# A change to a kernel

A Trainium2 kernel in Tile for eight cores. Each change is traced through the code before it is run; then its result is given, and at the end why.

## The inputs

From the reference program:

~~~python
kernel_name = 'mk_seq_preln_d1_jaxref_r4_206d28'
~~~

The reference program's inputs, by name, type and shape, before any split over the cores:

~~~text
L0_attn_x: bfloat16 [8, 1024, 256]
L0_attn_Wqkv: bfloat16 [256, 768]
L0_attn_Wo: bfloat16 [256, 256]
L0_attn_bo: bfloat16 [256]
L0_ffn_cn_w1: bfloat16 [256, 256]
L0_ffn_cn_b1: bfloat16 [256]
L0_ffn_cn_w2: bfloat16 [256, 128]
L0_ffn_cn_b2: bfloat16 [128]
L0_ffn_cn_w3: bfloat16 [128, 64]
L0_ffn_cn_b3: bfloat16 [64]
L0_ffn_cn_w4: bfloat16 [64, 1]
L0_ffn_cn_b4: bfloat16 [1]
L0_ffn_gc_w1: bfloat16 [256, 128]
L0_ffn_gc_b1: bfloat16 [128]
L0_ffn_gc_w2: bfloat16 [128, 64]
L0_ffn_gc_b2: bfloat16 [64]
L0_ffn_gc_w3: bfloat16 [64, 1]
L0_ffn_gc_b3: bfloat16 [1]
L0_ffn_adaptive_range: bfloat16 [1]
~~~

## The kernel

This version passes the check below.

~~~python
from contextlib import ExitStack
import ml_dtypes
import numpy as np
from concourse import mybir
from concourse.kernels.custom_comms.mesh import tile_mesh_allgather_device
BF = mybir.dt.bfloat16
F32 = mybir.dt.float32
ACT = mybir.ActivationFunctionType
ALU = mybir.AluOpType
T, C, H, D = 1024, 256, 16, 16
G = 4
EPS = 1e-5
def input_shard_spec():
    return {"L0_attn_x": (("core_a", "core_b", "hbm"), None, None)}
def _constants():
    half = D // 2
    inv = 1.0 / 10000.0 ** (np.arange(half, dtype=np.float64) / half)
    ang = np.arange(T, dtype=np.float64)[None, :] * inv[:, None]
    cos = np.repeat(np.cos(ang), 2, axis=0)
    sin = np.repeat(np.sin(ang), 2, axis=0)
    sin[0::2] *= -1.0
    trig = np.tile(np.concatenate([cos, sin], axis=0), (4, 1))
    fold = np.zeros((128, 128))
    for r in range(128):
        for c in range(128):
            if r // 32 == c // 32 and r % 16 == c % 16:
                fold[r, c] = 1.0
    bf = ml_dtypes.bfloat16
    return trig.astype(bf), fold.astype(bf), np.eye(128).astype(bf)
def kernel(tc, ins, outs):
    nc = tc.nc
    out = outs[0]
    trig_np, fold_np, eye_np = _constants()
    trig_d = nc.inline_tensor(trig_np, name="c_trig")
    fold_d = nc.inline_tensor(fold_np, name="c_fold")
    eye_d = nc.inline_tensor(eye_np, name="c_eye")
    I = {k.replace("L0_", ""): v for k, v in ins.items()}
    with (
        tc.sbuf_pool(name="const", bufs=1) as cp,
        tc.sbuf_pool(name="work", bufs=3) as wp,
        tc.psum_pool(name="ps", bufs=1) as pp,
        ExitStack() as stack,
    ):
        sp = stack.enter_context(tc.psum_pool(name="scores", bufs=3))
        nc.scalar.preload_act_table_set("natural_log_exp_and_others")
        xv = I["attn_x"][0].rearrange("(t p) c -> p t c", p=128)
        x = cp.tile([128, 8, C], BF, name="x")
        nc.sync.dma_start(out=x[:, 0:4, :], in_=xv[:, 0:4, :])
        wqkv = cp.tile([128, 2, 768], BF, name="wqkv")
        nc.scalar.dma_start(out=wqkv[:], in_=I["attn_Wqkv"][:, :].rearrange("(k p) n -> p k n", p=128))
        eye = cp.tile([128, 128], BF, name="eye")
        nc.sync.dma_start(out=eye[:], in_=eye_d[:, :])
        trig = cp.tile([128, T], BF, name="trig")
        nc.scalar.dma_start(out=trig[:], in_=trig_d[:, :])
        fold = cp.tile([128, 128], BF, name="fold")
        nc.sync.dma_start(out=fold[:], in_=fold_d[:, :])
        nc.sync.dma_start(out=x[:, 4:8, :], in_=xv[:, 4:8, :])
        def load(key, shape, view):
            t = cp.tile(shape, BF, name="w_" + key)
            nc.sync.dma_start(out=t[:], in_=view)
            return t
        wo = load("wo", [128, 2, C], I["attn_Wo"][:, :].rearrange("(k p) n -> p k n", p=128))
        w1 = load("w1", [128, 2, C], I["ffn_cn_w1"][:, :].rearrange("(k p) n -> p k n", p=128))
        w2 = load("w2", [128, 2, 128], I["ffn_cn_w2"][:, :].rearrange("(k p) n -> p k n", p=128))
        w3 = load("w3", [128, 64], I["ffn_cn_w3"][:, :])
        w4 = cp.tile([128, 2], BF, name="w4")
        nc.gpsimd.memset(w4[:], 0.0)
        b3 = cp.tile([128, 1], BF, name="b3")
        for j in range(2):
            nc.sync.dma_start(out=w4[64 * j : 64 * j + 64, j : j + 1], in_=I["ffn_cn_w4"][:, :])
            nc.sync.dma_start(
                out=b3[64 * j : 64 * j + 64, :], in_=I["ffn_cn_b3"][:].rearrange("(p o) -> p o", o=1)
            )
        b1 = load("b1", [128, 2], I["ffn_cn_b1"][:].rearrange("(k p) -> p k", p=128))
        b2 = load("b2", [128, 1], I["ffn_cn_b2"][:].rearrange("(p o) -> p o", o=1))
        b4 = load("b4", [128, 1], I["ffn_cn_b4"][:].partition_broadcast(128))
        g1 = load("g1", [128, 2, 128], I["ffn_gc_w1"][:, :].rearrange("(k p) n -> p k n", p=128))
        g2 = load("g2", [128, 64], I["ffn_gc_w2"][:, :])
        g3 = load("g3", [64, 1], I["ffn_gc_w3"][:, :])
        gb1 = load("gb1", [128, 1], I["ffn_gc_b1"][:].rearrange("(p o) -> p o", o=1))
        gb2 = load("gb2", [64, 1], I["ffn_gc_b2"][:].rearrange("(p o) -> p o", o=1))
        gb3 = load("gb3", [128, 1], I["ffn_gc_b3"][:].partition_broadcast(128))
        ar = load("ar", [128, 1], I["ffn_adaptive_range"][:].partition_broadcast(128))
        bo = load("bo", [128, C], I["attn_bo"][:].partition_broadcast(128))
        wq = cp.tile([128, 2, H, 32], BF, name="wq")
        wk = cp.tile([128, 2, H, 32], BF, name="wk")
        for dst, off, eng in ((wk, 256, nc.vector), (wq, 0, nc.gpsimd)):
            src = wqkv[:, :, off : off + 256]
            for k in range(2):
                s4 = src[:, k, :].rearrange("p (h d) -> p h d", d=16)
                eng.tensor_copy(dst[:, k, :, 0:16], s4)
                s5 = src[:, k, :].rearrange("p (h i two) -> p h i two", i=8, two=2)
                d5 = dst[:, k, :, 16:32].rearrange("p h (i two) -> p h i two", two=2)
                eng.tensor_copy(d5[:, :, :, 0], s5[:, :, :, 1])
                eng.tensor_copy(d5[:, :, :, 1], s5[:, :, :, 0])
        V = cp.tile([128, 8, H, 32], BF, name="V")
        nc.gpsimd.memset(V[:, :, :, 16:32], 1.0)
        xn = cp.tile([128, 8, C], BF, name="xn")
        xnT = cp.tile([128, 2, T], BF, name="xnT")
        Qa = cp.tile([128, G, T], BF, name="Qa")
        Ka = cp.tile([128, G, T], BF, name="Ka")
        Kr = cp.tile([128, G, T], BF, name="Kr")
        On = cp.tile([128, 8, C], BF, name="On")
        OT = cp.tile([128, 2, T], BF, name="OT")
        xb = cp.tile([128, 8, C], F32, name="xb")
        x1 = cp.tile([128, 8, C], F32, name="x1")
        x0 = cp.tile([128, 8, C], BF, name="x0")
        x0T = cp.tile([128, 2, T], BF, name="x0T")
        j0 = cp.tile([128, 8, C], BF, name="j0")
        AB = cp.tile([128, 8, 2 * C], BF, name="AB")
        ones = cp.tile([128, 1], BF, name="ones")
        nc.gpsimd.memset(ones[:], 1.0 / T)
        eps = cp.tile([128, 1], F32, name="eps")
        nc.gpsimd.memset(eps[:], EPS)
        vcopy = nc.vector.tensor_copy
        def ln_stats(src, t0, n):
            mv = wp.tile([128, n, 2], F32, name="bnmv", bufs=3)
            for i in range(n):
                st = wp.tile([128, 6], F32, name="bnst", bufs=3)
                nc.vector.bn_stats(st[:], src[:, t0 + i, :])
                nc.vector.bn_aggr(mv[:, i, :], st[:])
            return mv
        def ln_apply(src, dst, t0, n, mv):
            r = wp.tile([128, n], F32, name="rstd", bufs=3)
            nc.scalar.activation(r[:], mv[:, :, 1], ACT.Ln, bias=eps[:])
            nc.scalar.activation(r[:], r[:], ACT.Exp, scale=-0.5)
            for i in range(n):
                nc.vector.tensor_scalar(
                    dst[:, t0 + i, :], src[:, t0 + i, :], mv[:, i, 0:1], r[:, i : i + 1], ALU.subtract, ALU.mult
                )
        def misc(shape, dt, name):
            return pp.tile(shape, dt, name=name, tag="misc", bufs=1)
        def transposes(src, dstT, t0, n, eng):
            ps = misc([128, 2, n, 128], BF, "tp")
            for i in range(n):
                for k in range(2):
                    nc.tensor.transpose(ps[:, k, i, :], src[:, t0 + i, k * 128 : (k + 1) * 128], eye[:])
            eng(dstT[:, :, t0 * 128 : (t0 + n) * 128], ps[:].rearrange("p k a b -> p k (a b)"))
        def project(w, dst, g, qt, ps):
            sl = slice(qt * 512, (qt + 1) * 512)
            for k in range(2):
                nc.tensor.matmul(
                    ps, w[:, k, 4 * g : 4 * g + 4, :].rearrange("p h d -> p (h d)"), xnT[:, k, sl],
                    start=(k == 0), stop=(k == 1),
                )
            nc.vector.tensor_tensor(dst[:, g, sl], ps, trig[:, sl], ALU.mult)
        def folded(g, qt, ps, eng):
            sl = slice(qt * 512, (qt + 1) * 512)
            nc.tensor.matmul(ps, fold[:], Ka[:, g, sl], start=True, stop=True)
            eng(Kr[:, g, sl], ps)
        def values(t, n, ps, eng):
            for j in range(n):
                for k in range(2):
                    nc.tensor.matmul(
                        ps[:, j, :], xnT[:, k, (t + j) * 128 : (t + j + 1) * 128], wqkv[:, k, 512:768],
                        start=(k == 0), stop=(k == 1),
                    )
            eng(V[:, t : t + n, :, 0:16], ps.rearrange("p j (h d) -> p j h d", d=16))
        def f_q(g, qt):
            return lambda: project(wq, Qa, g, qt, misc([128, 512], F32, "qp")[:])
        def f_k(g, qt):
            return lambda: project(wk, Ka, g, qt, misc([128, 512], F32, "kp")[:])
        def f_fold(g, qt):
            return lambda: folded(g, qt, misc([128, 512], F32, "kfp")[:], vcopy)
        def f_v(t):
            return lambda: values(t, 2, misc([128, 2, C], F32, "vp")[:], vcopy)
        def units(qt):
            d = 4 * qt
            u = [[(kb, 0, 512, 0)] for kb in range(d)]
            return u + [[(d, 0, 512, 0)], [(d + 1, 128, 384, 0), (d + 3, 384, 128, 384)], [(d + 2, 256, 256, 0)]]
        steps = [(g, qt, u, i) for g in range(G) for qt in range(2) for i, u in enumerate(units(qt))]
        Ps, Os = {}, {}
        def scores(s, pair):
            g, qt, unit, _ = steps[s]
            S = sp.tile([128, 2, 512], F32, name="S", tag="S", bufs=3)
            P = wp.tile([128, 2, 512], BF, name="P", bufs=8)
            Ps[s, pair] = P
            for kb, c0, w, off in unit:
                for j in range(2):
                    r = 32 * (2 * pair + j)
                    nc.tensor.matmul(
                        S[:, j, off : off + w],
                        Kr[r : r + 32, g, kb * 128 : (kb + 1) * 128],
                        Qa[r : r + 32, g, qt * 512 + c0 : qt * 512 + 512],
                        start=True, stop=True, skip_group_check=True,
                    )
            width = sum(u[2] for u in unit)
            nc.scalar.activation(P[:, :, 0:width], S[:, :, 0:width], ACT.Exp, scale=D**-0.5)
            for kb, c0, w, off in unit:
                if kb >= 4 * qt:
                    blk = P[:, :, off : off + 128]
                    nc.gpsimd.affine_select(
                        blk, blk, pattern=[[0, 2], [1, 128]], compare_op=ALU.is_ge, fill=0.0,
                        base=0, channel_multiplier=-1,
                    )
        def weighted(s):
            g, qt, unit, i = steps[s]
            if i == 0:
                Os[g, qt] = pp.tile([128, 512], F32, name="O", tag="O", bufs=1)
            O = Os[g, qt]
            n = len(units(qt))
            for kb, c0, w, off in unit:
                for pair in range(2):
                    P = Ps[s, pair]
                    for j in range(2):
                        h = 2 * pair + j
                        nc.tensor.matmul(
                            O[32 * h : 32 * h + 32, c0:512], V[:, kb, 4 * g + h, :], P[:, j, off : off + w],
                            start=(i == 0), stop=(i == n - 1), skip_group_check=True,
                            tile_position=(0, 32 * h),
                        )
            return i == n - 1
        def normalize(g, t, osb, n):
            ps = misc([128, n, 4, 32], BF, "ot")
            for i in range(n):
                nc.tensor.transpose(
                    ps[:, i, :, :].rearrange("p h d -> p (h d)"), osb[:, i * 128 : (i + 1) * 128], eye[:]
                )
            rec = wp.tile([128, n, 4, 1], F32, name="rec", bufs=2)
            nc.vector.reciprocal(rec[:], ps[:, :, :, 16:17])
            nc.vector.tensor_tensor(
                On[:, t : t + n, 64 * g : 64 * g + 64].rearrange("p t (h d) -> p t h d", d=16),
                ps[:, :, :, 0:16], rec[:].to_broadcast([128, n, 4, 16]), ALU.mult,
            )
        def flip(k, t, n, eng):
            ps = misc([128, n, 128], BF, "flip")
            for i in range(n):
                nc.tensor.transpose(ps[:, i, :], On[:, t + i, k * 128 : (k + 1) * 128], eye[:])
            eng(OT[:, k, t * 128 : (t + n) * 128], ps[:].rearrange("p a b -> p (a b)"))
        def finish_group(g, qt):
            osb = wp.tile([128, 512], BF, name="osb", bufs=2)
            vcopy(osb[:], Os[g, qt][:])
            queue.insert(0, (None, lambda: normalize(g, 4 * qt, osb, 4)))
            if g % 2:
                queue.insert(2, (None, lambda: flip(g // 2, 4 * qt, 4, vcopy)))
        def out_proj(t, ks, dst):
            ps = misc([128, 2, C], F32, "yp")
            for j in range(2):
                for k in ks:
                    nc.tensor.matmul(
                        ps[:, j, :], OT[:, k, (t + j) * 128 : (t + j + 1) * 128], wo[:, k, :],
                        start=(k == ks[0]), stop=(k == ks[-1]),
                    )
            nc.vector.tensor_tensor(dst[:, t : t + 2, :], ps[:], xb[:, t : t + 2, :], ALU.add)
        def twist(t):
            q = [x0[:, t : t + 2, 64 * m : 64 * m + 64] for m in range(4)]
            z = [j0[:, t : t + 2, 64 * m : 64 * m + 64] for m in range(4)]
            nc.gpsimd.tensor_copy(z[0], q[2])
            nc.gpsimd.tensor_scalar(z[1], q[3], -1.0, None, ALU.mult)
            nc.gpsimd.tensor_scalar(z[2], q[0], -1.0, None, ALU.mult)
            nc.gpsimd.tensor_copy(z[3], q[1])
        def f_ab(t, eng):
            def go():
                ps = misc([128, 2 * C], F32, "abp")
                for k in range(2):
                    nc.tensor.matmul(
                        ps[:], x0T[:, k, t * 128 : (t + 1) * 128], wAB[:, k, :], start=(k == 0), stop=(k == 1)
                    )
                eng(AB[:, t, :], ps[:])
            return go
        gparts = []
        def gsum(t0):
            ps = misc([128, 2], F32, "gm")
            for t in range(t0, t0 + 4):
                for k in range(2):
                    nc.tensor.matmul(
                        ps[:, k : k + 1], x0[:, t, k * 128 : (k + 1) * 128], ones[:],
                        start=(t == t0 and k == 0), stop=(t == t0 + 3), skip_group_check=True,
                    )
            s = cp.tile([128, 2], F32, name=f"gs{t0}")
            nc.vector.tensor_copy(s[:], ps[:])
            gparts.append(s)
        mvs = {}
        def f_post0():
            def stats(t):
                out_proj(t, [0, 1], x1)
                mvs[t] = ln_stats(x1, t, 2)
            def apply(t):
                ln_apply(x1, x0, t, 2, mvs[t])
                twist(t)
            fs = [lambda: stats(0), lambda: stats(2), lambda: out_proj(4, [0], xb), lambda: apply(0)]
            fs += [lambda: out_proj(6, [0], xb), lambda: apply(2)]
            fs += [lambda: transposes(x0, x0T, 0, 4, vcopy), lambda: gsum(0)]
            return fs + [f_ab(t, vcopy) for t in range(4)]
        mv = ln_stats(x, 0, 4)
        ln_apply(x, xn, 0, 4, mv)
        transposes(xn, xnT, 0, 4, nc.scalar.copy)
        ps = sp.tile([128, 2, 512], F32, name="kq0", tag="S", bufs=3)
        project(wk, Ka, 0, 0, ps[:, 0, :])
        project(wq, Qa, 0, 0, ps[:, 1, :])
        ps = sp.tile([128, 4, C], F32, name="v0", tag="S", bufs=3)
        folded(0, 0, misc([128, 512], F32, "kf0")[:], nc.scalar.copy)
        values(0, 4, ps[:], nc.scalar.copy)
        mv = ln_stats(x, 4, 4)
        ln_apply(x, xn, 4, 4, mv)
        sgn = cp.tile([128, 1], F32, name="sgn")
        nc.gpsimd.memset(sgn[0:64, :], 1.0)
        nc.gpsimd.memset(sgn[64:128, :], -1.0)
        wAB = cp.tile([128, 2, 2 * C], BF, name="wAB")
        for k in range(2):
            nc.gpsimd.tensor_copy(wAB[:, k, 0:C], w1[:, k, :])
        nc.gpsimd.tensor_scalar(wAB[:, 0, C:], w1[:, 1, :], sgn[:], -1.0, ALU.mult, ALU.mult)
        nc.gpsimd.tensor_scalar(wAB[:, 1, C:], w1[:, 0, :], sgn[:], None, ALU.mult)
        for t in range(8):
            nc.gpsimd.tensor_tensor(xb[:, t, :], x[:, t, :], bo[:], ALU.add)
        queue = [("X", lambda: transposes(xn, xnT, 4, 4, vcopy)), (("Q", 0, 1), f_q(0, 1))]
        queue += [(("K", 0, 1), f_k(0, 1)), (("K", 0, 1), f_fold(0, 1)), (("V", 1), f_v(4)), (("V", 1), f_v(6))]
        for g in range(1, G):
            for qt in range(2):
                queue += [(("K", g, qt), f_k(g, qt)), (("Q", g, qt), f_q(g, qt)), (("K", g, qt), f_fold(g, qt))]
        def pop():
            if queue:
                queue.pop(0)[1]()
        def need(key):
            while any(k == key for k, _ in queue):
                pop()
        def ready(s):
            g, qt, unit, i = steps[s]
            need(("Q", g, qt))
            if unit[0][0] >= 4 * qt:
                need(("K", g, qt))
        N = len(steps)
        with tc.manual_schedule(engines={mybir.EngineType.PE, mybir.EngineType.Activation}):
            scores(0, 0)
            scores(0, 1)
            for s in range(N + 1):
                if s + 1 < N:
                    ready(s + 1)
                    scores(s + 1, 0)
                    scores(s + 1, 1)
                if s >= 1:
                    g, qt, unit, _ = steps[s - 1]
                    if qt == 1 and unit[0][0] >= 4:
                        need(("V", 1))
                    if weighted(s - 1):
                        if (g, qt) != (G - 1, 1):
                            finish_group(g, qt)
                        if (g, qt) == (G - 1, 0):
                            queue += [(None, f) for f in f_post0()]
                if s < N:
                    pop()
                    if s < 3 or s >= N - 7:
                        pop()
            while queue:
                pop()
            g, qt = G - 1, 1
            osb = wp.tile([128, 512], BF, name="osb", bufs=2)
            for c0 in (0, 256):
                vcopy(osb[:, c0 : c0 + 256], Os[g, qt][:, c0 : c0 + 256])
            for t in (4, 6):
                normalize(g, t, osb[:, (t - 4) * 128 : (t - 2) * 128], 2)
            for t in (4, 6):
                flip(1, t, 2, nc.scalar.copy)
            for t in (4, 6):
                out_proj(t, [1], x1)
                mvs[t] = ln_stats(x1, t, 2)
            for t in (4, 6):
                ln_apply(x1, x0, t, 2, mvs[t])
            nc.scalar.preload_act_table_set("gelu_and_others")
            for t in (4, 6):
                transposes(x0, x0T, t, 2, nc.scalar.copy)
                twist(t)
            gsum(4)
        stack.close()
        fp = stack.enter_context(tc.psum_pool(name="ffn", bufs=3, reuse_waits="tile"))
        g3r = cp.tile([64, 128], BF, name="g3r")
        nc.gpsimd.tensor_copy(g3r[:], g3[:].to_broadcast([64, 128]))
        b4h = cp.tile([128, 1], F32, name="b4h")
        nc.gpsimd.tensor_scalar(b4h[:], b4[:], 0.5, None, ALU.mult)
        gb3h = cp.tile([128, 1], F32, name="gb3h")
        nc.gpsimd.tensor_scalar(gb3h[:], gb3[:], 0.5, None, ALU.mult)
        c3 = cp.tile([128, 1], F32, name="c3")
        nc.gpsimd.tensor_scalar(c3[:], ar[:], 0.3, None, ALU.mult)
        c7 = cp.tile([128, 1], F32, name="c7")
        nc.gpsimd.tensor_scalar(c7[:], ar[:], 0.7, None, ALU.mult)
        mine = cp.tile([128, 8, C], BF, name="mine")
        cA = cp.tile([128, 1], F32, name="cA")
        state = {}
        def global_net():
            gm = wp.tile([128, 2], BF, name="gmean")
            nc.vector.tensor_tensor(gm[:], gparts[0][:], gparts[1][:], ALU.add)
            ps = misc([128, 1], F32, "gh1")
            for k in range(2):
                nc.tensor.matmul(ps[:], g1[:, k, :], gm[:, k : k + 1], start=(k == 0), stop=(k == 1))
            gh1 = wp.tile([128, 1], BF, name="gh1s")
            nc.scalar.activation(gh1[:], ps[:], ACT.Gelu, bias=gb1[:])
            ps = misc([64, 1], F32, "gh2")
            nc.tensor.matmul(ps[:], g2[:], gh1[:], start=True, stop=True)
            gh2 = wp.tile([64, 1], BF, name="gh2s")
            nc.scalar.activation(gh2[:], ps[:], ACT.Gelu, bias=gb2[:])
            ps = misc([128, 1], F32, "gh3")
            nc.tensor.matmul(ps[:], g3r[:], gh2[:], start=True, stop=True)
            thg = wp.tile([128, 1], F32, name="thg")
            nc.scalar.activation(thg[:], ps[:], ACT.Tanh, bias=gb3h[:], scale=0.5)
            nc.vector.tensor_scalar(cA[:], thg[:], c7[:], 0.1, ALU.mult, ALU.add)
        def net(c, cyc):
            sl = slice(c * 256, (c + 1) * 256)
            ps = fp.tile([128, 2, 256], F32, name="h1p", tag="h1", bufs=3)
            h1 = wp.tile([128, 2, 256], BF, name="h1", bufs=4)
            for m in range(2):
                if cyc == 0:
                    for k in range(2):
                        nc.tensor.matmul(
                            ps[:, m, :], w1[:, k, m * 128 : (m + 1) * 128], x0T[:, k, sl], start=(k == 0), stop=(k == 1)
                        )
                else:
                    for i in range(2):
                        dst = ps[:, m, i * 128 : (i + 1) * 128]
                        da, db = state[c, "diag"][i]
                        nc.tensor.matmul(
                            dst, AB[:, 2 * c + i, m * 128 : (m + 1) * 128], da, start=True, stop=False,
                            skip_group_check=True,
                        )
                        nc.tensor.matmul(
                            dst, AB[:, 2 * c + i, C + m * 128 : C + (m + 1) * 128], db, start=False, stop=True,
                            skip_group_check=True,
                        )
                nc.scalar.activation(h1[:, m, :], ps[:, m, :], ACT.Gelu, bias=b1[:, m : m + 1])
            ps = fp.tile([128, 512], F32, name="hz", tag="hz", bufs=3)
            for k in range(2):
                nc.tensor.matmul(ps[:, 0:256], w2[:, k, :], h1[:, k, :], start=(k == 0), stop=(k == 1))
            h2 = wp.tile([128, 256], BF, name="h2", bufs=4)
            nc.scalar.activation(h2[:], ps[:, 0:256], ACT.Gelu, bias=b2[:])
            for i in range(2):
                nc.tensor.matmul(
                    ps[64 * i : 64 * i + 64, 256:384], w3[:], h2[:, i * 128 : (i + 1) * 128], start=True, stop=True,
                    skip_group_check=True, tile_position=(0, 64 * i),
                )
            h3 = wp.tile([128, 128], BF, name="h3", bufs=4)
            nc.scalar.activation(h3[:], ps[:, 256:384], ACT.Gelu, bias=b3[:])
            nc.tensor.matmul(ps[:, 384:386], h3[:], w4[:], start=True, stop=True, skip_group_check=True)
            th = wp.tile([128, 2], F32, name="th", bufs=8)
            nc.scalar.activation(th[:], ps[:, 384:386], ACT.Tanh, bias=b4h[:], scale=0.5)
            state[c, "th"] = th
        def small(name):
            return wp.tile([128, 2], F32, name=name, bufs=8)
        def update(c, cyc):
            cn = small("cn")
            nc.vector.tensor_scalar(cn[:], state[c, "th"][:], c3[:], cA[:], ALU.mult, ALU.add)
            if cyc == 0:
                a, b = None, cn
            else:
                a0, b0 = state[c, "ab"]
                a, b, t = small("a"), small("b"), small("t")
                nc.vector.tensor_tensor(t[:], cn[:], b0[:], ALU.mult)
                if a0 is None:
                    nc.vector.tensor_tensor(b[:], cn[:], b0[:], ALU.add)
                    nc.vector.tensor_scalar(a[:], t[:], -1.0, 1.0, ALU.mult, ALU.add)
                else:
                    nc.vector.tensor_tensor(a[:], a0[:], t[:], ALU.subtract)
                    nc.vector.tensor_tensor(t[:], cn[:], a0[:], ALU.mult)
                    nc.vector.tensor_tensor(b[:], b0[:], t[:], ALU.add)
            state[c, "ab"] = (a, b)
            if cyc < 2:
                ds = []
                for i in range(2):
                    dd = []
                    for v in (a, b):
                        if v is None:
                            dd.append(eye[:])
                            continue
                        d = wp.tile([128, 128], BF, name="diag", bufs=16)
                        nc.vector.tensor_scalar(d[:], eye[:], v[:, i : i + 1], None, ALU.mult)
                        dd.append(d[:])
                    ds.append(dd)
                state[c, "diag"] = ds
            else:
                for i in range(2):
                    t = 2 * c + i
                    t1 = wp.tile([128, C], F32, name="t1")
                    nc.vector.scalar_tensor_tensor(
                        t1[:], x0[:, t, :], a[:, i : i + 1], x1[:, t, :], ALU.mult, ALU.add
                    )
                    nc.vector.scalar_tensor_tensor(
                        mine[:, t, :], j0[:, t, :], b[:, i : i + 1], t1[:], ALU.mult, ALU.add
                    )
        net(0, 0)
        net(1, 0)
        global_net()
        for cyc in range(3):
            for c in range(4):
                if cyc or c > 1:
                    net(c, cyc)
                if cyc == 0 and c == 2:
                    for t in range(4, 8):
                        f_ab(t, vcopy)()
                update(c, cyc)
        every = cp.tile([128, 8, 8 * C], BF, name="every")
        tile_mesh_allgather_device(
            tc, every[:], mine[:].rearrange("p t c -> p (t c)"), "R p f -> S p R f", replica_groups=[list(range(8))]
        )
        for r in range(8):
            eng = nc.sync if r % 2 else nc.scalar
            eng.dma_start(
                out=out[r].rearrange("(t p) c -> p t c", p=128),
                in_=every[:, r, :].rearrange("p (t c) -> p t c", c=C),
            )
~~~

## The check

Each version is built for the chip and then run in the instruction-level simulator with its race detector on. The run must end, and the outputs must be finite and agree with the reference within bounds. A version can fail by a data race, a semaphore race, a deadlock, NaN or inf, wrong values, a read of memory that it has not written, or a refusal by the build. The simulator fills memory that was never written with NaN and refuses most reads of bytes that still belong to an earlier tile. Tile gives a tile its slot at its first write; tiles of one tag take their slots in the order in which the code first writes them, while other ready work may be reordered; a deadlock over slots is found when the kernel is built.

## Change 1, to the kernel above

~~~diff
--- before.py
+++ after.py
@@ -84,15 +84,14 @@
         bo = load("bo", [128, C], I["attn_bo"][:].partition_broadcast(128))
         wq = cp.tile([128, 2, H, 32], BF, name="wq")
         wk = cp.tile([128, 2, H, 32], BF, name="wk")
-        for dst, off, eng in ((wk, 256, nc.vector), (wq, 0, nc.gpsimd)):
+        for dst, off, copy in ((wk, 256, nc.scalar.copy), (wq, 0, nc.gpsimd.tensor_copy)):
             src = wqkv[:, :, off : off + 256]
             for k in range(2):
-                s4 = src[:, k, :].rearrange("p (h d) -> p h d", d=16)
-                eng.tensor_copy(dst[:, k, :, 0:16], s4)
+                copy(dst[:, k, :, 0:16], src[:, k, :].rearrange("p (h d) -> p h d", d=16))
                 s5 = src[:, k, :].rearrange("p (h i two) -> p h i two", i=8, two=2)
                 d5 = dst[:, k, :, 16:32].rearrange("p h (i two) -> p h i two", two=2)
-                eng.tensor_copy(d5[:, :, :, 0], s5[:, :, :, 1])
-                eng.tensor_copy(d5[:, :, :, 1], s5[:, :, :, 0])
+                copy(d5[:, :, :, 0], s5[:, :, :, 1])
+                copy(d5[:, :, :, 1], s5[:, :, :, 0])
         V = cp.tile([128, 8, H, 32], BF, name="V")
         nc.gpsimd.memset(V[:, :, :, 16:32], 1.0)
         xn = cp.tile([128, 8, C], BF, name="xn")
@@ -128,8 +127,27 @@
                 nc.vector.tensor_scalar(
                     dst[:, t0 + i, :], src[:, t0 + i, :], mv[:, i, 0:1], r[:, i : i + 1], ALU.subtract, ALU.mult
                 )
+        misc_from = [(pp, "misc", 1)]
+        I32 = mybir.dt.int32
+        def ln_newton(src, dst, t0, n, mv):
+            v = wp.tile([128, n], F32, name="nv", bufs=3)
+            nc.vector.tensor_scalar(v[:], mv[:, :, 1], EPS, None, ALU.add)
+            y = wp.tile([128, n], F32, name="ny", bufs=3)
+            nc.vector.tensor_scalar(y[:].bitcast(I32), v[:].bitcast(I32), 1, None, ALU.logical_shift_right)
+            nc.vector.tensor_scalar(y[:].bitcast(I32), y[:].bitcast(I32), -1, 0x5F3759DF, ALU.mult, ALU.add)
+            t = wp.tile([128, n], F32, name="nt", bufs=3)
+            for _ in range(3):
+                nc.vector.tensor_tensor(t[:], y[:], y[:], ALU.mult)
+                nc.vector.tensor_tensor(t[:], t[:], v[:], ALU.mult)
+                nc.vector.tensor_scalar(t[:], t[:], -0.5, 1.5, ALU.mult, ALU.add)
+                nc.vector.tensor_tensor(y[:], y[:], t[:], ALU.mult)
+            for i in range(n):
+                nc.vector.tensor_scalar(
+                    dst[:, t0 + i, :], src[:, t0 + i, :], mv[:, i, 0:1], y[:, i : i + 1], ALU.subtract, ALU.mult
+                )
         def misc(shape, dt, name):
-            return pp.tile(shape, dt, name=name, tag="misc", bufs=1)
+            pool, tag, bufs = misc_from[0]
+            return pool.tile(shape, dt, name=name, tag=tag, bufs=bufs)
         def transposes(src, dstT, t0, n, eng):
             ps = misc([128, 2, n, 128], BF, "tp")
             for i in range(n):
@@ -168,7 +186,8 @@
             d = 4 * qt
             u = [[(kb, 0, 512, 0)] for kb in range(d)]
             return u + [[(d, 0, 512, 0)], [(d + 1, 128, 384, 0), (d + 3, 384, 128, 384)], [(d + 2, 256, 256, 0)]]
-        steps = [(g, qt, u, i) for g in range(G) for qt in range(2) for i, u in enumerate(units(qt))]
+        order = [(0, 0), (1, 0), (0, 1), (2, 0), (3, 0), (1, 1), (2, 1), (3, 1)]
+        steps = [(g, qt, u, i) for g, qt in order for i, u in enumerate(units(qt))]
         Ps, Os = {}, {}
         def scores(s, pair):
             g, qt, unit, _ = steps[s]
@@ -282,17 +301,15 @@
             fs += [lambda: out_proj(6, [0], xb), lambda: apply(2)]
             fs += [lambda: transposes(x0, x0T, 0, 4, vcopy), lambda: gsum(0)]
             return fs + [f_ab(t, vcopy) for t in range(4)]
-        mv = ln_stats(x, 0, 4)
-        ln_apply(x, xn, 0, 4, mv)
+        for t in (0, 2):
+            ln_apply(x, xn, t, 2, ln_stats(x, t, 2))
         transposes(xn, xnT, 0, 4, nc.scalar.copy)
         ps = sp.tile([128, 2, 512], F32, name="kq0", tag="S", bufs=3)
         project(wk, Ka, 0, 0, ps[:, 0, :])
         project(wq, Qa, 0, 0, ps[:, 1, :])
-        ps = sp.tile([128, 4, C], F32, name="v0", tag="S", bufs=3)
         folded(0, 0, misc([128, 512], F32, "kf0")[:], nc.scalar.copy)
-        values(0, 4, ps[:], nc.scalar.copy)
-        mv = ln_stats(x, 4, 4)
-        ln_apply(x, xn, 4, 4, mv)
+        for t in (4, 6):
+            ln_apply(x, xn, t, 2, ln_stats(x, t, 2))
         sgn = cp.tile([128, 1], F32, name="sgn")
         nc.gpsimd.memset(sgn[0:64, :], 1.0)
         nc.gpsimd.memset(sgn[64:128, :], -1.0)
@@ -303,66 +320,6 @@
         nc.gpsimd.tensor_scalar(wAB[:, 1, C:], w1[:, 0, :], sgn[:], None, ALU.mult)
         for t in range(8):
             nc.gpsimd.tensor_tensor(xb[:, t, :], x[:, t, :], bo[:], ALU.add)
-        queue = [("X", lambda: transposes(xn, xnT, 4, 4, vcopy)), (("Q", 0, 1), f_q(0, 1))]
-        queue += [(("K", 0, 1), f_k(0, 1)), (("K", 0, 1), f_fold(0, 1)), (("V", 1), f_v(4)), (("V", 1), f_v(6))]
-        for g in range(1, G):
-            for qt in range(2):
-                queue += [(("K", g, qt), f_k(g, qt)), (("Q", g, qt), f_q(g, qt)), (("K", g, qt), f_fold(g, qt))]
-        def pop():
-            if queue:
-                queue.pop(0)[1]()
-        def need(key):
-            while any(k == key for k, _ in queue):
-                pop()
-        def ready(s):
-            g, qt, unit, i = steps[s]
-            need(("Q", g, qt))
-            if unit[0][0] >= 4 * qt:
-                need(("K", g, qt))
-        N = len(steps)
-        with tc.manual_schedule(engines={mybir.EngineType.PE, mybir.EngineType.Activation}):
-            scores(0, 0)
-            scores(0, 1)
-            for s in range(N + 1):
-                if s + 1 < N:
-                    ready(s + 1)
-                    scores(s + 1, 0)
-                    scores(s + 1, 1)
-                if s >= 1:
-                    g, qt, unit, _ = steps[s - 1]
-                    if qt == 1 and unit[0][0] >= 4:
-                        need(("V", 1))
-                    if weighted(s - 1):
-                        if (g, qt) != (G - 1, 1):
-                            finish_group(g, qt)
-                        if (g, qt) == (G - 1, 0):
-                            queue += [(None, f) for f in f_post0()]
-                if s < N:
-                    pop()
-                    if s < 3 or s >= N - 7:
-                        pop()
-            while queue:
-                pop()
-            g, qt = G - 1, 1
-            osb = wp.tile([128, 512], BF, name="osb", bufs=2)
-            for c0 in (0, 256):
-                vcopy(osb[:, c0 : c0 + 256], Os[g, qt][:, c0 : c0 + 256])
-            for t in (4, 6):
-                normalize(g, t, osb[:, (t - 4) * 128 : (t - 2) * 128], 2)
-            for t in (4, 6):
-                flip(1, t, 2, nc.scalar.copy)
-            for t in (4, 6):
-                out_proj(t, [1], x1)
-                mvs[t] = ln_stats(x1, t, 2)
-            for t in (4, 6):
-                ln_apply(x1, x0, t, 2, mvs[t])
-            nc.scalar.preload_act_table_set("gelu_and_others")
-            for t in (4, 6):
-                transposes(x0, x0T, t, 2, nc.scalar.copy)
-                twist(t)
-            gsum(4)
-        stack.close()
-        fp = stack.enter_context(tc.psum_pool(name="ffn", bufs=3, reuse_waits="tile"))
         g3r = cp.tile([64, 128], BF, name="g3r")
         nc.gpsimd.tensor_copy(g3r[:], g3[:].to_broadcast([64, 128]))
         b4h = cp.tile([128, 1], F32, name="b4h")
@@ -375,7 +332,6 @@
         nc.gpsimd.tensor_scalar(c7[:], ar[:], 0.7, None, ALU.mult)
         mine = cp.tile([128, 8, C], BF, name="mine")
         cA = cp.tile([128, 1], F32, name="cA")
-        state = {}
         def global_net():
             gm = wp.tile([128, 2], BF, name="gmean")
             nc.vector.tensor_tensor(gm[:], gparts[0][:], gparts[1][:], ALU.add)
@@ -394,97 +350,193 @@
             nc.scalar.activation(thg[:], ps[:], ACT.Tanh, bias=gb3h[:], scale=0.5)
             nc.vector.tensor_scalar(cA[:], thg[:], c7[:], 0.1, ALU.mult, ALU.add)
         def net(c, cyc):
-            sl = slice(c * 256, (c + 1) * 256)
-            ps = fp.tile([128, 2, 256], F32, name="h1p", tag="h1", bufs=3)
-            h1 = wp.tile([128, 2, 256], BF, name="h1", bufs=4)
+            t0 = 4 * c
+            sl = slice(c * 512, (c + 1) * 512)
+            h1 = wp.tile([128, 2, 512], BF, name="h1", bufs=3)
             for m in range(2):
+                ps = fp.tile([128, 512], F32, name="h1p", tag="f", bufs=6)
                 if cyc == 0:
                     for k in range(2):
                         nc.tensor.matmul(
-                            ps[:, m, :], w1[:, k, m * 128 : (m + 1) * 128], x0T[:, k, sl], start=(k == 0), stop=(k == 1)
+                            ps[:], w1[:, k, m * 128 : (m + 1) * 128], x0T[:, k, sl], start=(k == 0), stop=(k == 1)
                         )
                 else:
-                    for i in range(2):
-                        dst = ps[:, m, i * 128 : (i + 1) * 128]
-                        da, db = state[c, "diag"][i]
-                        nc.tensor.matmul(
-                            dst, AB[:, 2 * c + i, m * 128 : (m + 1) * 128], da, start=True, stop=False,
-                            skip_group_check=True,
-                        )
-                        nc.tensor.matmul(
-                            dst, AB[:, 2 * c + i, C + m * 128 : C + (m + 1) * 128], db, start=False, stop=True,
-                            skip_group_check=True,
-                        )
-                nc.scalar.activation(h1[:, m, :], ps[:, m, :], ACT.Gelu, bias=b1[:, m : m + 1])
-            ps = fp.tile([128, 512], F32, name="hz", tag="hz", bufs=3)
+                    for i in range(4):
+                        for q, d in enumerate(state[c, "diag"][i]):
+                            nc.tensor.matmul(
+                                ps[:, i * 128 : (i + 1) * 128],
+                                AB[:, t0 + i, q * C + m * 128 : q * C + (m + 1) * 128], d,
+                                start=(q == 0), stop=(q == 1), skip_group_check=True,
+                            )
+                nc.scalar.activation(h1[:, m, :], ps[:], ACT.Gelu, bias=b1[:, m : m + 1])
+            yield
+            ps = fp.tile([128, 512], F32, name="h2p", tag="f", bufs=6)
             for k in range(2):
-                nc.tensor.matmul(ps[:, 0:256], w2[:, k, :], h1[:, k, :], start=(k == 0), stop=(k == 1))
-            h2 = wp.tile([128, 256], BF, name="h2", bufs=4)
-            nc.scalar.activation(h2[:], ps[:, 0:256], ACT.Gelu, bias=b2[:])
+                nc.tensor.matmul(ps[:], w2[:, k, :], h1[:, k, :], start=(k == 0), stop=(k == 1))
+            h2 = wp.tile([128, 512], BF, name="h2", bufs=3)
+            nc.scalar.activation(h2[:], ps[:], ACT.Gelu, bias=b2[:])
+            yield
+            ps = fp.tile([128, 260], F32, name="h3p", tag="f", bufs=6)
+            for j in range(2):
+                nc.tensor.matmul(
+                    ps[64 * j : 64 * j + 64, 0:256], w3[:], h2[:, j * 256 : (j + 1) * 256], start=True, stop=True,
+                    skip_group_check=True, tile_position=(0, 64 * j),
+                )
+            h3 = wp.tile([128, 256], BF, name="h3", bufs=3)
+            nc.scalar.activation(h3[:], ps[:, 0:256], ACT.Gelu, bias=b3[:])
+            yield
             for i in range(2):
                 nc.tensor.matmul(
-                    ps[64 * i : 64 * i + 64, 256:384], w3[:], h2[:, i * 128 : (i + 1) * 128], start=True, stop=True,
-                    skip_group_check=True, tile_position=(0, 64 * i),
-                )
-            h3 = wp.tile([128, 128], BF, name="h3", bufs=4)
-            nc.scalar.activation(h3[:], ps[:, 256:384], ACT.Gelu, bias=b3[:])
-            nc.tensor.matmul(ps[:, 384:386], h3[:], w4[:], start=True, stop=True, skip_group_check=True)
-            th = wp.tile([128, 2], F32, name="th", bufs=8)
-            nc.scalar.activation(th[:], ps[:, 384:386], ACT.Tanh, bias=b4h[:], scale=0.5)
+                    ps[:, 256 + i : 260 : 2], h3[:, i * 128 : (i + 1) * 128], w4[:], start=True, stop=True,
+                    skip_group_check=True,
+                )
+            th = wp.tile([128, 4], F32, name="th", bufs=4)
+            nc.scalar.activation(th[:], ps[:, 256:260], ACT.Tanh, bias=b4h[:], scale=0.5)
             state[c, "th"] = th
         def small(name):
-            return wp.tile([128, 2], F32, name=name, bufs=8)
+            return wp.tile([128, 4], F32, name=name, bufs=4)
         def update(c, cyc):
             cn = small("cn")
             nc.vector.tensor_scalar(cn[:], state[c, "th"][:], c3[:], cA[:], ALU.mult, ALU.add)
+            if cyc == 2:
+                for i in range(4):
+                    base, js = state[c, "pre"][i]
+                    nc.vector.scalar_tensor_tensor(
+                        mine[:, 4 * c + i, :], js[:], cn[:, i : i + 1], base[:], ALU.mult, ALU.add
+                    )
+                return
             if cyc == 0:
-                a, b = None, cn
+                state[c, "c1"] = cn
+                vs = (None, cn)
             else:
-                a0, b0 = state[c, "ab"]
+                c1 = state[c, "c1"]
                 a, b, t = small("a"), small("b"), small("t")
-                nc.vector.tensor_tensor(t[:], cn[:], b0[:], ALU.mult)
-                if a0 is None:
-                    nc.vector.tensor_tensor(b[:], cn[:], b0[:], ALU.add)
-                    nc.vector.tensor_scalar(a[:], t[:], -1.0, 1.0, ALU.mult, ALU.add)
-                else:
-                    nc.vector.tensor_tensor(a[:], a0[:], t[:], ALU.subtract)
-                    nc.vector.tensor_tensor(t[:], cn[:], a0[:], ALU.mult)
-                    nc.vector.tensor_tensor(b[:], b0[:], t[:], ALU.add)
-            state[c, "ab"] = (a, b)
-            if cyc < 2:
-                ds = []
-                for i in range(2):
-                    dd = []
-                    for v in (a, b):
-                        if v is None:
-                            dd.append(eye[:])
-                            continue
-                        d = wp.tile([128, 128], BF, name="diag", bufs=16)
-                        nc.vector.tensor_scalar(d[:], eye[:], v[:, i : i + 1], None, ALU.mult)
-                        dd.append(d[:])
-                    ds.append(dd)
-                state[c, "diag"] = ds
-            else:
-                for i in range(2):
-                    t = 2 * c + i
-                    t1 = wp.tile([128, C], F32, name="t1")
-                    nc.vector.scalar_tensor_tensor(
-                        t1[:], x0[:, t, :], a[:, i : i + 1], x1[:, t, :], ALU.mult, ALU.add
-                    )
-                    nc.vector.scalar_tensor_tensor(
-                        mine[:, t, :], j0[:, t, :], b[:, i : i + 1], t1[:], ALU.mult, ALU.add
-                    )
-        net(0, 0)
-        net(1, 0)
+                nc.vector.tensor_tensor(t[:], cn[:], c1[:], ALU.mult)
+                nc.vector.tensor_tensor(b[:], cn[:], c1[:], ALU.add)
+                nc.vector.tensor_scalar(a[:], t[:], -1.0, 1.0, ALU.mult, ALU.add)
+                vs = state[c, "ab"] = (a, b)
+            ds = []
+            for i in range(4):
+                dd = []
+                for v in vs:
+                    if v is None:
+                        dd.append(eye[:])
+                        continue
+                    d = wp.tile([128, 128], BF, name="diag", bufs=16)
+                    nc.vector.tensor_scalar(d[:], eye[:], v[:, i : i + 1], None, ALU.mult)
+                    dd.append(d[:])
+                ds.append(dd)
+            state[c, "diag"] = ds
+        def prefinal(c):
+            a, b = state[c, "ab"]
+            state[c, "pre"] = []
+            for i in range(4):
+                t = 4 * c + i
+                base = wp.tile([128, C], F32, name="base", bufs=8)
+                js = wp.tile([128, C], F32, name="js", bufs=8)
+                u = wp.tile([128, C], F32, name="u", bufs=4)
+                nc.gpsimd.tensor_scalar(u[:], x0[:, t, :], b[:, i : i + 1], None, ALU.mult)
+                nc.vector.scalar_tensor_tensor(
+                    base[:], x0[:, t, :], a[:, i : i + 1], x1[:, t, :], ALU.mult, ALU.add
+                )
+                nc.vector.scalar_tensor_tensor(
+                    base[:], j0[:, t, :], b[:, i : i + 1], base[:], ALU.mult, ALU.add
+                )
+                nc.vector.scalar_tensor_tensor(js[:], j0[:, t, :], a[:, i : i + 1], u[:], ALU.mult, ALU.subtract)
+                state[c, "pre"].append((base, js))
+        def f_v0():
+            values(0, 4, sp.tile([128, 4, C], F32, name="v0", tag="S", bufs=3)[:], vcopy)
+        def f_group(g, qt):
+            return [(("K", g, qt), f_k(g, qt)), (("K", g, qt), f_fold(g, qt)), (("Q", g, qt), f_q(g, qt))]
+        queue = [("V0", f_v0)] + f_group(1, 0)
+        queue += [("X", lambda: transposes(xn, xnT, 4, 4, vcopy)), (("Q", 0, 1), f_q(0, 1))]
+        queue += [(("K", 0, 1), f_k(0, 1)), (("K", 0, 1), f_fold(0, 1)), ("V1", f_v(4)), ("V1", f_v(6))]
+        for g, qt in order[3:]:
+            queue += f_group(g, qt)
+        def pop(i=0):
+            if queue:
+                queue.pop(i)[1]()
+        def need(key):
+            while True:
+                hit = [i for i, (k, _) in enumerate(queue) if k == key]
+                if not hit:
+                    return
+                pop(hit[0])
+        def ready(s):
+            g, qt, unit, i = steps[s]
+            if qt == 1:
+                need("X")
+            need(("Q", g, qt))
+            if qt == 0 or unit[0][0] >= 4:
+                need(("K", g, qt))
+        N = len(steps)
+        with tc.manual_schedule(engines={mybir.EngineType.PE, mybir.EngineType.Activation}):
+            scores(0, 0)
+            scores(0, 1)
+            for s in range(N + 1):
+                if s + 1 < N:
+                    ready(s + 1)
+                    scores(s + 1, 0)
+                    scores(s + 1, 1)
+                if s >= 1:
+                    g, qt, unit, _ = steps[s - 1]
+                    need("V0")
+                    if qt == 1 and unit[0][0] >= 4:
+                        need("V1")
+                    if weighted(s - 1):
+                        if (g, qt) != (G - 1, 1):
+                            finish_group(g, qt)
+                        if (g, qt) == (G - 1, 0):
+                            queue += [(None, f) for f in f_post0()]
+                if s < N - 1:
+                    pop()
+                    if s < 8 or s % 4 == 0:
+                        pop()
+            assert not queue
+            stack.close()
+            fp = stack.enter_context(tc.psum_pool(name="ffn", bufs=6, reuse_waits="tile"))
+            misc_from[0] = (fp, "f", 6)
+            nc.scalar.preload_act_table_set("gelu_and_others")
+            state = {}
+            thread = net(0, 0)
+            next(thread)
+            g, qt = G - 1, 1
+            osb = wp.tile([128, 512], BF, name="osb", bufs=2)
+            for c0 in (0, 256):
+                vcopy(osb[:, c0 : c0 + 256], Os[g, qt][:, c0 : c0 + 256])
+            for t in (4, 6):
+                normalize(g, t, osb[:, (t - 4) * 128 : (t - 2) * 128], 2)
+            for t in (4, 6):
+                flip(1, t, 2, vcopy)
+            for t in (4, 6):
+                out_proj(t, [1], x1)
+            next(thread)
+            next(thread)
+            mv = ln_stats(x1, 4, 4)
+            ln_newton(x1, x0, 4, 4, mv)
+            for _ in thread:
+                pass
+            gsum(4)
+            for t in (4, 6):
+                transposes(x0, x0T, t, 2, nc.scalar.copy)
+        for t in (4, 6):
+            twist(t)
         global_net()
-        for cyc in range(3):
-            for c in range(4):
-                if cyc or c > 1:
-                    net(c, cyc)
-                if cyc == 0 and c == 2:
-                    for t in range(4, 8):
-                        f_ab(t, vcopy)()
+        update(0, 0)
+        n1 = net(1, 0)
+        next(n1)
+        for t in range(4, 8):
+            f_ab(t, vcopy)()
+        for _ in n1:
+            pass
+        update(1, 0)
+        for cyc in (1, 2):
+            for c in range(2):
+                for _ in net(c, cyc):
+                    pass
                 update(c, cyc)
+                if cyc == 1:
+                    prefinal(c)
         every = cp.tile([128, 8, 8 * C], BF, name="every")
         tile_mesh_allgather_device(
             tc, every[:], mine[:].rearrange("p t c -> p (t c)"), "R p f -> S p R f", replica_groups=[list(range(8))]
~~~

### Trace

1. The diff in order.
   - wk/wq fill: three copies per `k`, with wk moved from Vector to `nc.scalar.copy`.
   - `misc_from` and `ln_newton`: tags nv, ny and nt, plus int32 bitcasts; `misc` becomes indirect.
   - `order`: the (g, qt) step order is no longer g-major.
   - Opening: two-tile layer norms; v0 moves to a queue item.
   - Old queue and loop removed and rebuilt below; the old drain `while queue: pop()` becomes `assert not queue`.
   - `net`: a generator over 512 tokens, PSUM tag "f" with bufs=6.
   - `update`: four columns; new `prefinal` (base, js, u).
   - The tail runs inside the manual schedule with `stack.close()` and pool `ffn`.

2. Scalar copy for wk. The source and destination are bf16 SBUF with strided patterns, and ScalarE accepts both. The shapes match: `dst[:, k, :, 0:16]` is 16x16 and `d5[:, :, :, 0]` is 16x8. wk columns 0:32 per head are all written before `project(wk, ...)`. This closes.

3. PSUM banks. Before the close: misc takes 1, O takes 1 and S takes 3x2 = 6, total 8. After the close: misc 1, O 1, f 6 = 8. `h1p` is 512 fp32 = 2 KiB, `yp` [128,2,256] fp32 is 2 KiB and `tp` with n=2 is 1 KiB, so each fits one bank.

4. `ln_newton`. Is the bit trick spoiled by fp32 arithmetic? The Trainium skill's VectorE page says integer operands are converted and are exact only below 2^24. `0x5F3759DF` minus half the bits then errs by about 64 units, a relative seed error near 1e-5. Three Newton rounds absorb that. y is written as int32 bits before it is read as fp32.

5. Is `state` or `fp` unbound when `net` runs? Both are assigned before `next(thread)` first enters the generator body. `prefinal(c)` follows the cycle-1 `update`, which sets `state[c, "ab"]`. `h3p` columns `256 + i : 260 : 2` fill 256 to 259 over i = 0 and 1, matching tile order 0, 2 and 1, 3 for j-halved h3. That is correct.

6. Step numbering under `order`. A qt=0 group has 3 units and a qt=1 group has 7. (0,0) is 0-2, (1,0) is 3-5, (0,1) is 6-12, (2,0) is 13-15, (3,0) is 16-18, (1,1) is 19-25, (2,1) is 26-32, (3,1) is 33-39, so N = 40. `weighted(s - 1)` finishes a group in trip s = last + 1: (3,0) in trip 19 and (1,1) in trip 26.

7. The queue starts with 25 entries: V0; K,F,Q of (1,0); X; Q01; K01; F01; V1; V1; then 15 entries for the last five groups. Trips 0-7 pop two, and later trips pop two only if `s % 4 == 0`.
   - s=0: V0, K10. s=1: F10, Q10. s=2: X, Q01.
   - s=3: norm(0,0) inserted; pops it and K01. s=4: F01, V1. s=5: V1, K20.
   - s=6: norm(1,0) at 0 and flip(0, t=0) at 2; pops norm and F20. s=7: flip, Q20.
   - s=8: K30, F30. s=9: Q30. s=10: K11. s=11: F11. s=12: Q11, K21.
   - s=13: norm(0,1) inserted and popped. s=14: F21. s=15: Q21.
   - s=16: norm(2,0) inserted; pops it and K31. s=17: F31. s=18: Q31. The queue is empty.

   Every `ready` and `need` finds its entries already popped, so none alters this count. For example, step 6 needs X and Q01, both gone in trip 2.

8. Trip 19: `weighted(18)` returns true for (3,0). `finish_group` puts norm(3,0) at 0 and flip(1, 0) behind it. Then `queue += [(None, f) for f in f_post0()]` adds 12 entries. Pops from here:
   - s=19: norm(3,0).
   - s=20: flip(1, 0) and stats(0). `out_proj(0, [0, 1], x1)` reads OT tokens 0-255 for k=0 (flip of trip 7) and k=1 (flip just issued). Both are written.
   - s=21: stats(2).
   - s=22: `lambda: out_proj(4, [0], xb)`.

9. What does trip 22 read? `OT[:, k, (t + j) * 128 : (t + j + 1) * 128]` with k=0, t=4, j=0 and 1 gives `OT[:, 0, 512:768]`. Who writes those bytes? The only writers of OT are the `flip` calls. `flip(g // 2, 4 * qt, 4, vcopy)` with k=0 and t=4 needs g=1, qt=1, so it comes from `finish_group(1, 1)` in trip 26. No other call covers k=0 above column 511; the tail's `flip(1, t, 2, vcopy)` writes k=1.

10. Could that flip be issued earlier by another path? It is inserted only after `weighted(25)`, in trip 26. `out_proj(6, [0], xb)` pops in trip 24 and reads `OT[:, 0, 768:1024]`, also before trip 26. In the old g-major order, (1,1) ended before (3,0), so the same list was safe there.

11. Can the scheduler place the read after the later write? Dependencies follow code order, so the trip-26 copy is a write after this read. PE is also under manual schedule, fixing matmul issue order. The OT tile already owns its slot through the flip of trip 7, so no slot refusal arises. Columns 512:1023 of k=0 have had no write at all.

12. `assert not queue`: 14 entries in trip 19, plus norm and flip of (1,1) and norm(2,1), make 17. Trips 19 to 38 offer 25 pops, so the build passes the assertion.

13. Weighing. The matmul in trip 22 takes never-written SBUF as its stationary operand, on every schedule. Its sum goes into `xb[:, 4:6, :]`, then x1 and the output, so the NaN fill would also spread. Since the first event is the read itself, the forecast is a read of unwritten memory, with NaN as its consequence.

Verdict before the run: it reads memory that it has not written, or goes out of bounds (chance of passing: 3 in 100).

### Result

The version read memory that it had not written, or went out of bounds.

~~~text
concourse.bass_interp.WorkerFailure: Worker process crashed during simulation: 1 (exit code 1), 2 (exit code 1), 3 (exit code 1), 4 (exit code 1), 5 (exit code 1), 6 (exit code 1), 7 (exit code 1), 8 (exit code 1)
Worker 1 raised RuntimeError: Attempt to read data for sbuf tensor OT_177 (id: 37) accessed memory that's uninitialized
(The other workers' errors are in this exception's `raised`, and on stderr.)
~~~

## Trying a fix

Steps 9 and 10 found this fault: the message's `OT_177` is the kernel's `OT`, read by `out_proj(4, [0], xb)` in trip 22 before the (1, 1) flip exists. Both k=0 projections must be queued after that flip, which keeps the new `order`.

~~~diff
--- before.py
+++ after.py
@@ -298,6 +298,5 @@
                 ln_apply(x1, x0, t, 2, mvs[t])
                 twist(t)
-            fs = [lambda: stats(0), lambda: stats(2), lambda: out_proj(4, [0], xb), lambda: apply(0)]
-            fs += [lambda: out_proj(6, [0], xb), lambda: apply(2)]
+            fs = [lambda: stats(0), lambda: stats(2), lambda: apply(0), lambda: apply(2)]
             fs += [lambda: transposes(x0, x0T, 0, 4, vcopy), lambda: gsum(0)]
             return fs + [f_ab(t, vcopy) for t in range(4)]
@@ -489,4 +488,6 @@
                         if (g, qt) == (G - 1, 0):
                             queue += [(None, f) for f in f_post0()]
+                        if (g, qt) == (1, 1):
+                            queue += [(None, lambda: out_proj(4, [0], xb)), (None, lambda: out_proj(6, [0], xb))]
                 if s < N - 1:
                     pop()
~~~

Trip 26 queues norm, f_ab(1), flip, f_ab(2), f_ab(3) and then both projections. The flip pops in trip 28 and the projections in trips 30 and 31, so all their `OT` columns are written. The queue is empty before norm(2, 1) in trip 33, so the assertion holds. The tail reads `xb` afterwards. The main risk is a fault in the rewritten tail, which the first run never reached; recounting its slots and columns shows none. Chance of passing: 85 in 100.

The patched version passed the check.

The patched version passed in the simulator and was not run on a chip. The patch cures the fault: both k=0 projections now follow the flip that writes their columns. They move from trips 22 and 24 to 30 and 31, and the new `order` stays. Another place to mend is `order`, with (1, 1) ahead of (3, 0), which gives up part of the change. The pass also covers the tail as one whole, not its lines singly.

## Why change 1 failed

The rule, from the check's text, is that a version can fail by a read of memory that it has not written; here the `OT` columns had to be written before the matmul read them.

The projection lines also stand in the passing kernel. There `for g in range(G) for qt in range(2)` finished (1, 1) before (3, 0), so its flip was queued ahead of them.

The results on a chip would be wrong (not run): by the code, `xb` for tokens 512 to 1023 would take sums from unwritten bytes and carry them into `x1` and the output.

The trace in hindsight. The forecast was right. Steps 8, 9 and 10 decided it, and they hold. The counts hold too: 25 initial entries, an empty queue after trip 18, 12 entries from `f_post0()`, and the 17 entries against 25 pops of step 12. Step 11 has one wrong label: the flip of (1, 1) is queued in trip 26, but it is popped, and its copy issued, only in trip 28. The copy still comes after the read. The result bears out step 13: the read itself stopped the run, before any NaN reached an output. That run did not test the Newton start of step 4. The crash came during simulation, so the build had already accepted the pools of step 3. The patched version keeps the lines of both and passed the check, values included.

To carry over. When a change reorders the steps that feed a work queue, replay the pops and check, for each queued reader, that the code writing its exact slice is issued before that reader is popped. An order that the old loop gave for free may have been its only protection.
